# A change to a kernel

A Trainium2 kernel in raw Bass. Each change is traced through the code before it is run; then its result is given, and at the end why.

## The inputs

From the reference program:

~~~python
kernel_name = 'mk_xattn_seq_d4_seqx_r8_2d4f05'
~~~

The reference program's inputs, by name, type and shape:

~~~text
x: float32 [8, 256, 128]
ctx_768: float32 [8, 64, 96]
L0_xattn_wq1: float32 [128, 1024]
L0_xattn_wk1: float32 [128, 1024]
L0_xattn_wv1: float32 [128, 1024]
L0_xattn_wo1: float32 [1024, 128]
L0_xattn_bo1: float32 [128]
L0_xattn_wq2: float32 [128, 1024]
L0_xattn_wk2: float32 [96, 1024]
L0_xattn_wv2: float32 [96, 1024]
L0_xattn_wo2: float32 [1024, 128]
L0_xattn_bo2: float32 [128]
L0_xattn_w_ff1: float32 [128, 1024]
L0_xattn_b_ff1: float32 [1024]
L0_xattn_w_ff2: float32 [512, 128]
L0_xattn_b_ff2: float32 [128]
L0_xattn_g1: float32 [128]
L0_xattn_b1: float32 [128]
L0_xattn_g2: float32 [128]
L0_xattn_b2: float32 [128]
L0_xattn_g3: float32 [128]
L0_xattn_b3: float32 [128]
L1_xattn_Wq: float32 [128, 128]
L1_xattn_Wk: float32 [128, 96]
L1_xattn_Wv: float32 [128, 96]
L1_xattn_Wo: float32 [128, 128]
L1_xattn_bo: float32 [128]
L2_xattn_pre_w1: float32 [96, 128]
L2_xattn_pre_w2: float32 [128, 128]
L2_xattn_norm_w: float32 [4, 128]
L2_xattn_in_proj_w: float32 [4, 512, 128]
L2_xattn_conv_w: float32 [4, 256, 4]
L2_xattn_conv_b: float32 [4, 256]
L2_xattn_x_proj_w: float32 [4, 40, 256]
L2_xattn_dt_proj_w: float32 [4, 256, 8]
L2_xattn_dt_proj_b: float32 [4, 256]
L2_xattn_A_log: float32 [4, 256, 16]
L2_xattn_D_param: float32 [4, 256]
L2_xattn_out_proj_w: float32 [4, 128, 256]
L2_xattn_final_norm_w: float32 [128]
L3_xattn_ln1_g: float32 [128]
L3_xattn_ln1_b: float32 [128]
L3_xattn_ln2_g: float32 [128]
L3_xattn_ln2_b: float32 [128]
L3_xattn_ln3_g: float32 [128]
L3_xattn_ln3_b: float32 [128]
L3_xattn_Wq1: float32 [128, 1024]
L3_xattn_Wk1: float32 [128, 1024]
L3_xattn_Wv1: float32 [128, 1024]
L3_xattn_Wo1: float32 [1024, 128]
L3_xattn_bo1: float32 [128]
L3_xattn_Wq2: float32 [128, 1024]
L3_xattn_Wk2: float32 [96, 1024]
L3_xattn_Wv2: float32 [96, 1024]
L3_xattn_Wo2: float32 [1024, 128]
L3_xattn_bo2: float32 [128]
L3_xattn_Wff1: float32 [128, 1024]
L3_xattn_bff1: float32 [1024]
L3_xattn_Wff2: float32 [512, 128]
L3_xattn_bff2: float32 [128]
~~~

## The kernel

This version passes the check below. Parts that the changes do not touch are left out, as marked.

~~~python
from contextlib import ExitStack
import concourse.bass as bass
from concourse import mybir
F32 = mybir.dt.float32
F32R = mybir.dt.float32r
ALU = mybir.AluOpType
ACT = mybir.ActivationFunctionType
AX = mybir.AxisListType
P = 128
BATCH, TOKENS, DIM = 8, 256, 128
CTX, CTX_DIM = 64, 96
SEQ = CTX + TOKENS
HEADS = 16
PAIRS = HEADS // 2
FF = 512
STATES, DT_RANK, CONV = 16, 8, 4
LAYERS = 4
EPS = 1e-5
BANK = 512
ARENA = 19203 + 640
QUADS = HEADS // 4
STEPS = 2 * QUADS
W_DT, W_X_COLS = 192, 448
V_ALOG, V_CONVB, V_D, V_NORM, V_COLS = 0, 32, 34, 36, 37
DEEP = 4
SPLIT = 14
def program(nc, ins, out):
    ctx = ExitStack()
    with ctx:
        def sb(name, shape, dt=F32):
            return ctx.enter_context(nc.sbuf_tensor(name, shape, dt))
        def sem(name):
            return ctx.enter_context(nc.semaphore(name))
        resid = sb("resid", [P, BATCH, SEQ])
        mean_w = sb("mean_w", [P, P])
        ident = sb("ident", [P, P])
        sel = sb("sel", [P, 32, P], F32R)
        ctxT = sb("ctxT", [CTX_DIM, BATCH * CTX])
        small = sb("small", [P, 64])
        wk1 = sb("wk1", [P, PAIRS, P])
        bq1 = sb("bq1", [P, PAIRS, 2 * P])
        wv1 = sb("wv1", [P, 2 * BANK])
        wo1 = sb("wo1", [P, PAIRS, P])
        wk2 = sb("wk2", [P, PAIRS, CTX_DIM])
        bq2 = sb("bq2", [P, PAIRS, 2 * P])
# ... lines 46 to 60 left out
        m1 = sb("m1", [P, HEADS, P])
# ... lines 62 to 67 left out
            def __init__(self):
                self.at = 0
            def take(self, cols, parts=P):
                a = arena[0:parts, self.at:self.at + cols]
                self.at += cols
                assert self.at <= ARENA, self.at
                return a
        ps = ctx.enter_context(nc.psum_tensor("ps", [P, 8, BANK], F32))
        def phase(name, signals):
            return {x: sem(f"{name}_{x}") for x in signals.split()}
        ld = phase("ld", "x0 x1 x2 x3 self0 cross0 ff0 small pre cross1 self3 cross3 ff3 mvec out")
        const = phase("const", "pool mean ident sel")
        SELF = ("fold_full fold_free xb kq kq0 kq1 s_full max exp rinv scaled misc_full misc_free "
                "pt_full0 pt_full1 pt_free0 pt_free1 av ot fold_done spare_full spare_free")
        CROSS = ("foldm_full foldm_a foldm_d kx_full kx_a kx_d ctxb v_full v_free xb s_full max sub exp sum rinv scaled "
                 "pt_full0 pt_full1 pt_free0 pt_free1 y_full resid")
        FFN = "g_full a_full gelu ff y_full resid"
        LN = "mean cent sq var lnv rstd xhat done"
        ph = {}
        def instances(name, signals, who):
            sems = phase(name, signals)
            for k, (n, folds) in enumerate(who):
                ph[n] = dict(first=(k == 0), seqs=BATCH * k, folds=folds, **sems)
        instances("self", SELF, [("self0", 0), ("self3", PAIRS)])
        instances("cross", CROSS, [("cross0", 0), ("cross1", 16), ("cross3", 24)])
        instances("ff", FFN, [("ff0", 0), ("ff3", 0)])
        ln = phase("ln", LN)
        for k, n in enumerate(("ln01", "ln02", "ln03", "ln31", "ln32", "ln33")):
            ph[n] = dict(k=4 * k, ready=(ln["done"], 4 * k + 4), **ln)
        mb = phase("mamba", "pre_full pre_e pre_l pre_s pre_t pre_done raw w_z w_x w_o fold nega0 nega "
                            "sq ms lnv rs hn conv cv xe xc xl xs xi z_full z ze zc zl zg zs xd_full x96 hi x2 "
                            "zdt_full a_cur b_cur abs relu er e l c q s1 s2 dt u bfull cfull da cev dbu h hc yfull y0 yg o_full resid")
        fin = phase("fin", "sq ms lnv rs xn")
        VEC = {"g01": 0, "b01": 1, "g02": 2, "b02": 3, "g03": 4, "b03": 5, "bo01": 6, "bo02": 7, "bf02": 8,
               "g31": 9, "b31": 10, "g32": 11, "b32": 12, "g33": 13, "b33": 14, "bo31": 15, "bo32": 16, "bf32": 17,
               "bo1": 18, "final": 19, "bf01": 20, "bf31": 28}
        def vec(name, n=1, at=0):
            c = VEC[name] + at
            return small[:, c:c + n]
        def tokens(b, n=1):
            if n == 1:
                return resid[:, bass.ds(b, 1), CTX:SEQ].rearrange("p a t -> p (a t)")
            return resid[:, b:b + n, CTX:SEQ]
        block = ctx.enter_context(nc.Block())
        def ln_buffers():
            a = Arena()
            xn = a.take(BATCH * TOKENS).rearrange("p (b t) -> p b t", t=TOKENS)
            cent = a.take(4 * BANK).rearrange("p (c t) -> p c t", t=BANK)
            sq = a.take(4 * BANK).rearrange("p (c t) -> p c t", t=BANK)
            return xn, cent, sq
        def ln_tensor(pe, s, before):
            xn, cent, sq = ln_buffers()
            if before:
                pe.wait_ge(*before)
            for c in range(4):
                if not before:
                    pe.wait_ge(ld[f"x{c}"], 16)
                nc.tensor.matmul(ps[:, c, :], mean_w[:], tokens(2 * c, 2), start=True, stop=True).then_inc(s["mean"], 1)
            for c in range(4):
                pe.wait_ge(s["sq"], s["k"] + c + 1)
                nc.tensor.matmul(ps[:, 4 + c, :], mean_w[:], sq[:, c, :], start=True, stop=True).then_inc(s["var"], 1)
        def ln_scalar(act, s, before=None):
            xn, cent, sq = ln_buffers()
            for c in range(4):
                act.wait_ge(s["cent"], s["k"] + c + 1)
                nc.scalar.activation(sq[:, c, :], cent[:, c, :], ACT.Square).then_inc(s["sq"], 1)
            for c in range(4):
                act.wait_ge(s["var"], s["k"] + c + 1)
                nc.scalar.activation(ps[:, c, :], ps[:, 4 + c, :], ACT.Ln, bias=EPS).then_inc(s["lnv"], 1)
                act.wait_ge(s["lnv"], s["k"] + c + 1)
                nc.scalar.activation(ps[:, c, :], ps[:, c, :], ACT.Exp, scale=-0.5).then_inc(s["rstd"], 1)
        def ln_vector(dve, s, g, b):
            xn, cent, sq = ln_buffers()
            for c in range(4):
                dve.wait_ge(s["mean"], s["k"] + c + 1)
                nc.vector.tensor_tensor(cent[:, c, :].rearrange("p (a t) -> p a t", a=2), tokens(2 * c, 2),
                                        ps[:, c, :].rearrange("p (a t) -> p a t", a=2), ALU.subtract).then_inc(s["cent"], 1)
            for c in range(4):
                dve.wait_ge(s["rstd"], s["k"] + c + 1)
                nc.vector.scalar_tensor_tensor(cent[:, c, :], cent[:, c, :], vec(g), ps[:, c, :], ALU.mult, ALU.mult).then_inc(s["xhat"], 1)
                dve.wait_ge(s["xhat"], s["k"] + c + 1)
                nc.vector.tensor_scalar(xn[:, 2 * c:2 * c + 2, :].rearrange("p a t -> p (a t)"), cent[:, c, :], vec(b), None, ALU.add).then_inc(s["done"], 1)
        def fold_pieces(groups):
            cols = HEADS // groups * P
            return [(g, c) for g in range(groups) for c in range(0, cols, BANK)], min(cols, BANK)
        def fold_tensor(pe, a, b, groups, parts, full, freed, past, k):
            pieces, n = fold_pieces(groups)
            a = a[:].rearrange("p g c -> p (g c)")
            b = b[:].rearrange("p g c -> p (g c)")
            for g, c in pieces:
                if k >= 4:
                    pe.wait_ge(freed[k % 2], past // 2 + (k - 4) // 2 + 1)
                at = g * (HEADS // groups * P) + c
                nc.tensor.matmul(ps[0:parts, k % 4, 0:n], a[:, g * parts:(g + 1) * parts], b[:, at:at + n], start=True, stop=True).then_inc(full, 1)
                k += 1
            return k
        def fold_copy(eng, copy, par, dst, groups, parts, full, freed, past, k, scale):
            pieces, n = fold_pieces(groups)
            dst = dst[:].rearrange("p h c -> p (h c)")
            for g, c in pieces:
                at = g * (HEADS // groups * P) + c
                if k % 2 == par:
                    eng.wait_ge(full, past + k + 1)
                    copy(dst[0:parts, at:at + n], ps[0:parts, k % 4, 0:n], scale).then_inc(freed[par], 1)
                k += 1
            return k
        def act_copy(o, i, scale=1.0):
            return nc.scalar.activation(o, i, ACT.Copy, scale=scale)
        def dve_copy(o, i, scale=1.0):
            return nc.vector.tensor_scalar(o, i, scale, None, ALU.mult) if scale != 1.0 else nc.vector.tensor_copy(o, i)
        def self_buffers():
            a = Arena()
            B = {}
            B["xn"] = a.take(BATCH * TOKENS).rearrange("p (b t) -> p b t", t=TOKENS)
            B["xb"] = a.take(TOKENS)
            B["kx"] = a.take(HEADS * TOKENS).rearrange("p (h t) -> p h t", t=TOKENS)
            B["v"] = a.take(2 * 1024).rearrange("p (j c) -> p j c", j=2)
            B["p"] = a.take(2 * 1024).rearrange("p (s h t) -> p s h t", s=2, t=TOKENS)
            B["pt"] = a.take(4 * 1024).rearrange("p (s h j t) -> p s h j t", s=2, h=4, j=2)
            B["ot"] = a.take(PAIRS * TOKENS).rearrange("p (g t) -> p g t", t=TOKENS)
            B["max"] = a.take(8).rearrange("p (s h) -> p s h", s=2)
            B["sum"] = a.take(8).rearrange("p (s h) -> p s h", s=2)
            B["rinv"] = a.take(8).rearrange("p (s h) -> p s h", s=2)
            return B
        MISC, SPARE = 6, 3
        def self_loop(eng, body):
            with eng.Fori(0, BATCH - 1) as b:
                body(b, True)
            body(BATCH - 1, False)
        def self_tensor(pe, s, lnp, weights):
            B = self_buffers()
            pe.wait_ge(*weights)
            pe.wait_ge(*lnp["ready"])
            fold_tensor(pe, wk1, bq1, PAIRS, P, s["fold_full"], (s["fold_free"], s["fold_done"]), s["folds"], 0)
            pe.wait_ge(s["fold_free"], s["folds"] // 2 + 4)
            pe.wait_ge(s["fold_done"], s["folds"] // 2 + 4)
            xb, kx, v, p, pt, ot = (B[n] for n in ("xb", "kx", "v", "p", "pt", "ot"))
            def keys(b, h, where):
                return nc.tensor.matmul(where, m1[:, h, :], B["xn"][:, bass.ds(b, 1), :].rearrange("p a t -> p (a t)"), start=True, stop=True)
            def first_keys(b, t):
                pe.wait_ge(s["exp"], (b + s["seqs"]) * STEPS + (STEPS - 1 + t))
                for h in range(4 * t, 4 * t + 4):
                    mm = keys(b, h, ps[:, h // 2, (h % 2) * TOKENS:(h % 2 + 1) * TOKENS])
                mm.then_inc(s["kq"], 1)
            def body(b, follow):
                nb = b + s["seqs"]
                def misc(k):
                    pe.wait_ge(s["misc_free"], nb * MISC + (k + 1))
                    return ps[:, 7, :], s["misc_full"]
                def spare(k):
                    if k == 0:
                        pe.wait_ge(s["ot"], nb * QUADS + 1)
                    pe.wait_ge(s["spare_free"], nb * SPARE + (k + 1))
                    return ps[:, 6, :], s["spare_full"]
                def value(k, place):
                    where, full = place
                    j, c = divmod(k, 2)
                    nc.tensor.matmul(where, xb[:, j * P:(j + 1) * P], wv1[:, c * BANK:(c + 1) * BANK], start=True, stop=True).then_inc(full, 1)
                def keys_late(k, place):
                    where, full = place
                    h = 2 * k
                    keys(b, h, where[:, 0:TOKENS])
                    keys(b, h + 1, where[:, TOKENS:BANK]).then_inc(full, 1)
                def scores(st):
                    q, t = divmod(st, 2)
                    if st >= 2:
                        pe.wait_ge(s["exp"], nb * STEPS + (STEPS + st - 1))
                    for i in range(2):
                        h = 4 * q + 2 * i
                        mm = nc.tensor.matmul(ps[:, 2 * t + i, :], xb[:, t * P:(t + 1) * P], kx[:, h:h + 2, :], start=True, stop=True)
                    mm.then_inc(s["s_full"], 1)
                def transposes(st):
                    q, t = divmod(st, 2)
                    pe.wait_ge(s["scaled"], nb * STEPS + (st + 1))
                    for f, (full, freed) in enumerate(((s["pt_full0"], s["pt_free0"]), (s["pt_full1"], s["pt_free1"]))):
                        pe.wait_ge(freed, nb * STEPS + (st + 1))
                        for i in range(2):
                            for j in range(2):
                                c = (2 * i + j) * P
                                mm = nc.tensor.transpose(ps[:, 4 + f, c:c + P], p[:, t, 2 * f + i, j * P:(j + 1) * P], ident[:])
                        mm.then_inc(full, 1)
                def head_outputs(q):
                    pe.wait_ge(s["pt_free0"], nb * STEPS + (2 * q + 3))
                    pe.wait_ge(s["pt_free1"], nb * STEPS + (2 * q + 3))
                    pe.wait_ge(s["ot"], nb * QUADS + (q + 1))
                    for g in range(2):
                        for j in range(2):
                            for o in range(2):
                                h = 4 * q + 2 * g + o
                                mm = nc.tensor.matmul(ps[64 * o:64 * o + 64, 6, g * TOKENS:(g + 1) * TOKENS], v[:, j, h * 64:(h + 1) * 64],
                                                      pt[:, q % 2, 2 * g + o, j, :], start=(j == 0), stop=(j == 1), skip_group_check=True)
                    mm.then_inc(s["av"], 1)
                pe.wait_ge(s["xb"], nb + 1)
                value(0, misc(0))
                value(1, spare(0))
                pe.wait_ge(s["kq0"], nb + 1)
                scores(0)
                pe.wait_ge(s["kq1"], nb + 1)
                scores(1)
                value(2, misc(1))
                value(3, spare(1))
                keys_late(4, misc(2))
                keys_late(5, spare(2))
                for st in range(STEPS):
                    if st == 2:
                        pe.wait_ge(s["spare_free"], nb * SPARE + 4)
                    if st == 4:
                        pe.wait_ge(s["misc_free"], nb * MISC + 6)
                    if st + 2 < STEPS:
# ... lines 277 to 279 left out
                    if follow and st == STEPS - 2:
                        first_keys(b + 1, 0)
                    transposes(st)
                    if st % 2 == 0 and st:
                        head_outputs(st // 2 - 1)
                head_outputs(QUADS - 1)
                if follow:
                    first_keys(b + 1, 1)
                pe.wait_ge(s["ot"], nb * QUADS + (QUADS + 1))
                where, full = misc(5)
                for g in range(PAIRS):
                    mm = nc.tensor.matmul(where[:, 0:TOKENS], wo1[:, g, :], ot[:, g, :], start=(g == 0), stop=(g == PAIRS - 1))
                mm.then_inc(full, 1)
            first_keys(0, 0)
            first_keys(0, 1)
            self_loop(pe, body)
        def self_scalar(act, s, lnp):
            B = self_buffers()
            fold_copy(act, act_copy, 0, m1, PAIRS, P, s["fold_full"], (s["fold_free"], s["fold_done"]), s["folds"], 0, 0.125)
            if s["first"]:
                act.sem_inc(s["exp"], STEPS)
            kx, v, p, pt = (B[n] for n in ("kx", "v", "p", "pt"))
            def first_keys(nb):
                act.wait_ge(s["kq"], nb * 2 + 1)
                act_copy(kx[:, 0:4, :].rearrange("p h t -> p (h t)"), ps[:, 0:2, :].rearrange("p k c -> p (k c)")).then_inc(s["kq0"], 1)
            def body(b, follow):
                nb = b + s["seqs"]
                def exps(st):
                    q, t = divmod(st, 2)
                    act.wait_ge(s["max"], nb * STEPS + (st + 1))
                    for i in range(4):
                        e = nc.scalar.activation(p[:, t, i, :], ps[:, 2 * t + i // 2, (i % 2) * TOKENS:(i % 2 + 1) * TOKENS], ACT.Exp,
                                                 bias=B["max"][:, t, i:i + 1], accum_out=B["sum"][:, t, i:i + 1])
                    e.then_inc(s["exp"], 1)
                def keys_late(k, use):
                    act.wait_ge(s["misc_full"], nb * MISC + (use + 1))
                    act_copy(kx[:, 2 * k:2 * k + 2, :].rearrange("p h t -> p (h t)"), ps[:, 7, :]).then_inc(s["misc_free"], 1)
                def value(j):
                    act.wait_ge(s["spare_full"], nb * SPARE + (j + 1))
                    act_copy(v[:, j, BANK:2 * BANK], ps[:, 6, :]).then_inc(s["spare_free"], 1)
                def turn(st):
                    q, t = divmod(st, 2)
                    act.wait_ge(s["pt_full1"], nb * STEPS + (st + 1))
                    act_copy(pt[:, q % 2, 2:4, :, t * P:(t + 1) * P], ps[:, 5, :].rearrange("p (i j t) -> p i j t", i=2, j=2)).then_inc(s["pt_free1"], 1)
                value(0)
                exps(0)
                exps(1)
                value(1)
                keys_late(4, 2)
                for st in range(STEPS):
                    if follow and st == STEPS - 1:
                        first_keys(nb + 1)
                    turn(st)
                    if st == 1:
                        keys_late(6, 3)
                    if st + 2 < STEPS:
                        exps(st + 2)
            first_keys(s["seqs"])
            self_loop(act, body)
        def self_vector(dve, s, bias):
            B = self_buffers()
            fold_copy(dve, dve_copy, 1, m1, PAIRS, P, s["fold_full"], (s["fold_free"], s["fold_done"]), s["folds"], 0, 0.125)
            for c in (s["misc_free"], s["spare_free"], s["pt_free0"], s["pt_free1"], s["ot"]) if s["first"] else ():
                dve.sem_inc(c, 1)
            kx, v, p, pt, ot = (B[n] for n in ("kx", "v", "p", "pt", "ot"))
            def first_keys(nb):
                dve.wait_ge(s["kq"], nb * 2 + 2)
                dve_copy(kx[:, 4:8, :].rearrange("p h t -> p (h t)"), ps[:, 2:4, :].rearrange("p k c -> p (k c)")).then_inc(s["kq1"], 1)
            def body(b, follow):
                nb = b + s["seqs"]
                def misc(k):
                    dve.wait_ge(s["misc_full"], nb * MISC + (k + 1))
                def maxima(st):
                    q, t = divmod(st, 2)
                    dve.wait_ge(s["s_full"], nb * STEPS + (st + 1))
                    nc.vector.tensor_reduce(B["max"][:, t, :], ps[:, 2 * t:2 * t + 2, :].rearrange("p k (h t) -> p (k h) t", h=2),
                                            AX.X, ALU.max, negate=True).then_inc(s["max"], 1)
                def inverse(st):
                    t = st % 2
                    dve.wait_ge(s["exp"], nb * STEPS + (STEPS + st + 1))
                    nc.vector.reciprocal(B["rinv"][:, t, :], B["sum"][:, t, :]).then_inc(s["rinv"], 1)
                def turn(st):
                    q, t = divmod(st, 2)
                    dve.wait_ge(s["pt_full0"], nb * STEPS + (st + 1))
                    dve_copy(pt[:, q % 2, 0:2, :, t * P:(t + 1) * P], ps[:, 4, :].rearrange("p (i j t) -> p i j t", i=2, j=2)).then_inc(s["pt_free0"], 1)
                def outputs(q):
                    dve.wait_ge(s["av"], nb * QUADS + (q + 1))
                    dve_copy(ot[:, 2 * q:2 * q + 2, :].rearrange("p g t -> p (g t)"), ps[:, 6, :]).then_inc(s["ot"], 1)
                misc(0)
                dve_copy(v[:, 0, 0:BANK], ps[:, 7, :]).then_inc(s["misc_free"], 1)
                maxima(0)
                maxima(1)
                misc(1)
                dve_copy(v[:, 1, 0:BANK], ps[:, 7, :]).then_inc(s["misc_free"], 1)
                inverse(0)
                dve.wait_ge(s["spare_full"], nb * SPARE + 3)
                dve_copy(kx[:, 10:12, :].rearrange("p h t -> p (h t)"), ps[:, 6, :]).then_inc(s["spare_free"], 1)
                inverse(1)
                for st in range(STEPS):
                    if st + 2 < STEPS:
                        maxima(st + 2)
                    turn(st)
                    if st == 2:
                        misc(4)
                        dve_copy(kx[:, 14:16, :].rearrange("p h t -> p (h t)"), ps[:, 7, :]).then_inc(s["misc_free"], 1)
                    if st + 2 < STEPS:
                        inverse(st + 2)
                    if st % 2 == 0 and st:
                        outputs(st // 2 - 1)
                outputs(QUADS - 1)
                if follow:
                    first_keys(nb + 1)
                misc(5)
                nc.vector.scalar_tensor_tensor(tokens(b), ps[:, 7, 0:TOKENS], vec(bias), tokens(b), ALU.add, ALU.add).then_inc(s["misc_free"], 1)
            first_keys(s["seqs"])
            self_loop(dve, body)
        def self_pool(pool, s, lnp):
            B = self_buffers()
            xn, xb, p = B["xn"], B["xb"], B["p"]
            pool.wait_ge(*lnp["ready"])
            with pool.Fori(0, BATCH) as b:
                nb = b + s["seqs"]
                nc.gpsimd.tensor_copy(xb, xn[:, bass.ds(b, 1), :].rearrange("p a t -> p (a t)")).then_inc(s["xb"], 1)
                for st in range(STEPS):
                    t = st % 2
                    pool.wait_ge(s["rinv"], nb * STEPS + (st + 1))
                    nc.gpsimd.tensor_tensor(p[:, t, :, :], p[:, t, :, :], B["rinv"][:, t, :].unsqueeze(2).to_broadcast([P, 4, TOKENS]),
                                            ALU.mult).then_inc(s["scaled"], 1)
        def cross_buffers():
            a = Arena()
            B = {}
# ... lines 411 to 421 left out
        def cross_loop(eng, body):
            with eng.Fori(0, BATCH // 2 - 1) as q:
                for j in range(2):
                    body(q * 2 + j, j, 2)
            for j in range(2):
                body(BATCH - 2 + j, j, 1 - j)
        def cross_tensor(pe, s, groups, before, weights):
            B = cross_buffers()
# ... lines 430 to 432 left out
            n = fold_tensor(pe, wv2, bo2, groups, CTX_DIM, s["foldm_full"], (s["foldm_a"], s["foldm_d"]), s["folds"], k)
            pe.wait_ge(s["foldm_a"], (s["folds"] + n) // 2)
            pe.wait_ge(s["foldm_d"], (s["folds"] + n) // 2)
            for h in range(HEADS):
                if h >= 4:
                    pe.wait_ge(s["kx_a"] if h % 2 == 0 else s["kx_d"], s["seqs"] + (h - 4) // 2 + 1)
                nc.tensor.matmul(ps[:, h % 4, :], m2[:, h, :], ctxT[:], start=True, stop=True).then_inc(s["kx_full"], 1)
            pe.wait_ge(s["kx_a"], s["seqs"] + HEADS // 2)
            pe.wait_ge(s["kx_d"], s["seqs"] + HEADS // 2)
            vo = vo2[:].rearrange("p (g o) c -> p g o c", o=2)
            xb, kx, v, p, pt, ctxb = (B[n] for n in ("xb", "kx", "v", "p", "pt", "ctxb"))
            def scores(b, r):
                nb = b + s["seqs"]
                pe.wait_ge(s["xb"], nb + 1)
                for t in range(2):
                    pe.wait_ge(s["sub"], nb * 2 + (t + 1))
                    for i in range(2):
                        mm = nc.tensor.matmul(ps[:, 2 * t + i, :], xb[:, r, t * P:(t + 1) * P], kx[:, 8 * i:8 * i + 8, bass.ds(b * CTX, CTX)], start=True, stop=True)
                    mm.then_inc(s["s_full"], 1)
            def body(b, r, follow):
                nb = b + s["seqs"]
                pe.wait_ge(s["ctxb"], nb + 1)
                for k in range(2):
                    pe.wait_ge(s["v_free"], nb * 2 + (k + 1))
                    for o in range(2):
                        mm = nc.tensor.matmul(ps[64 * o:64 * o + 64, 7, :], ctxb[:, r, :], vo[:, 4 * k:4 * k + 4, o, :], start=True, stop=True, skip_group_check=True)
                    mm.then_inc(s["v_full"], 1)
                for t in range(2):
                    pe.wait_ge(s["scaled"], nb * 2 + (t + 1))
                    for f, (full, freed) in enumerate(((s["pt_full0"], s["pt_free0"]), (s["pt_full1"], s["pt_free1"]))):
                        pe.wait_ge(freed, nb * 2 + (t + 1))
                        for i in range(4):
                            g = 4 * f + i
                            mm = nc.tensor.transpose(ps[:, 4 + f, i * P:(i + 1) * P], p[:, r, t, 2 * g:2 * g + 2, :].rearrange("p h j -> p (h j)"), ident[:])
                        mm.then_inc(full, 1)
                if follow == 2:
                    scores(b + 2, r)
# ... lines 470 to 473 left out
                for g in range(PAIRS):
                    mm = nc.tensor.matmul(ps[:, 6, 0:TOKENS], v[:, g, :], pt[:, g, :], start=(g == 0), stop=(g == PAIRS - 1))
                mm.then_inc(s["y_full"], 1)
            scores(0, 0)
            scores(1, 1)
            cross_loop(pe, body)
        def cross_scalar(act, s, groups, scale):
            B = cross_buffers()
            k = fold_copy(act, act_copy, 0, m2, groups, CTX_DIM, s["foldm_full"], (s["foldm_a"], s["foldm_d"]), s["folds"], 0, scale)
            fold_copy(act, act_copy, 0, vo2, groups, CTX_DIM, s["foldm_full"], (s["foldm_a"], s["foldm_d"]), s["folds"], k, 1.0)
            for h in range(0, HEADS, 2):
                act.wait_ge(s["kx_full"], 2 * s["seqs"] + h + 1)
                act_copy(B["kx"][:, h, :], ps[:, h % 4, :]).then_inc(s["kx_a"], 1)
            def exps(b, r, t):
                nb = b + s["seqs"]
                act.wait_ge(s["sub"], nb * 2 + (t + 3))
                e = B["p"][:, r, t, :, :].rearrange("p h j -> p (h j)")
                nc.scalar.activation(e, e, ACT.Exp).then_inc(s["exp"], 1)
            def body(b, r, follow):
                nb = b + s["seqs"]
                for k in range(2):
                    act.wait_ge(s["v_full"], nb * 2 + (k + 1))
                    act_copy(B["v"][:, 4 * k:4 * k + 4, :].rearrange("p g c -> p (g c)"), ps[:, 7, :]).then_inc(s["v_free"], 1)
                for t in range(2):
                    act.wait_ge(s["pt_full1"], nb * 2 + (t + 1))
                    act_copy(B["pt"][:, 4:8, t * P:(t + 1) * P], ps[:, 5, :].rearrange("p (g t) -> p g t", g=4)).then_inc(s["pt_free1"], 1)
                    if follow:
                        exps(b + 1, 1 - r, t)
# ... lines 502 to 504 left out
        def cross_vector(dve, s, groups, scale, bias):
            B = cross_buffers()
            k = fold_copy(dve, dve_copy, 1, m2, groups, CTX_DIM, s["foldm_full"], (s["foldm_a"], s["foldm_d"]), s["folds"], 0, scale)
            fold_copy(dve, dve_copy, 1, vo2, groups, CTX_DIM, s["foldm_full"], (s["foldm_a"], s["foldm_d"]), s["folds"], k, 1.0)
            for h in range(1, HEADS, 2):
                dve.wait_ge(s["kx_full"], 2 * s["seqs"] + h + 1)
                dve_copy(B["kx"][:, h, :], ps[:, h % 4, :]).then_inc(s["kx_d"], 1)
            for c, n in ((s["v_free"], 1), (s["sub"], 2), (s["pt_free0"], 1), (s["pt_free1"], 1), (s["resid"], 1)) if s["first"] else ():
                dve.sem_inc(c, n)
            p, pt, mx, sm, ri = (B[n] for n in ("p", "pt", "max", "sum", "rinv"))
            def shift(b, r, t):
                nb = b + s["seqs"]
                sc = ps[:, 2 * t:2 * t + 2, :].rearrange("p k (h j) -> p (k h) j", j=CTX)
                dve.wait_ge(s["s_full"], nb * 2 + (t + 1))
                nc.vector.tensor_reduce(mx[:, t, :], sc, AX.X, ALU.max).then_inc(s["max"], 1)
                dve.wait_ge(s["max"], nb * 2 + (t + 1))
                nc.vector.tensor_tensor(p[:, r, t, :, :], sc, mx[:, t, :].unsqueeze(2).to_broadcast([P, HEADS, CTX]), ALU.subtract).then_inc(s["sub"], 1)
            def inverse(b, r, t):
                nb = b + s["seqs"]
                dve.wait_ge(s["exp"], nb * 2 + (t + 1))
                nc.vector.tensor_reduce(sm[:, t, :], p[:, r, t, :, :], AX.X, ALU.add).then_inc(s["sum"], 1)
                dve.wait_ge(s["sum"], nb * 2 + (t + 1))
                nc.vector.reciprocal(ri[:, t, :], sm[:, t, :]).then_inc(s["rinv"], 1)
            def body(b, r, follow):
                nb = b + s["seqs"]
                for t in range(2):
                    if follow:
                        shift(b + 1, 1 - r, t)
                    dve.wait_ge(s["pt_full0"], nb * 2 + (t + 1))
                    dve_copy(pt[:, 0:4, t * P:(t + 1) * P], ps[:, 4, :].rearrange("p (g t) -> p g t", g=4)).then_inc(s["pt_free0"], 1)
                if follow:
                    inverse(b + 1, 1 - r, 0)
                    inverse(b + 1, 1 - r, 1)
                dve.wait_ge(s["y_full"], nb + 1)
                nc.vector.scalar_tensor_tensor(tokens(b), ps[:, 6, 0:TOKENS], vec(bias), tokens(b), ALU.add, ALU.add).then_inc(s["resid"], 1)
# ... lines 540 to 544 left out
        def xn_source(b):
            return cross_buffers()["xn"][:, bass.ds(b, 1), :].rearrange("p a t -> p (a t)")
        def cross_pool(pool, s, source, ready):
            B = cross_buffers()
            def stationary(b, r):
                nc.gpsimd.tensor_copy(B["xb"][:, r, :], source(b)).then_inc(s["xb"], 1)
                nc.gpsimd.tensor_copy(B["ctxb"][:, r, :], ctxT[:, bass.ds(b * CTX, CTX)]).then_inc(s["ctxb"], 1)
            def body(b, r, follow):
                nb = b + s["seqs"]
                for t in range(2):
                    pool.wait_ge(s["rinv"], nb * 2 + (t + 1))
                    p = B["p"][:, r, t, :, :]
                    nc.gpsimd.tensor_tensor(p, p, B["rinv"][:, t, :].unsqueeze(2).to_broadcast([P, HEADS, CTX]), ALU.mult).then_inc(s["scaled"], 1)
                if follow == 2:
                    pool.wait_ge(s["v_full"], nb * 2 + 2)
                    stationary(b + 2, r)
# ... lines 561 to 565 left out
        def ff_buffers():
            a = Arena()
            xn = a.take(BATCH * TOKENS).rearrange("p (b t) -> p b t", t=TOKENS)
            gel = a.take(4 * TOKENS).rearrange("p (m t) -> p m t", t=TOKENS)
            prod = a.take(4 * TOKENS).rearrange("p (m t) -> p m t", t=TOKENS)
            return xn, gel, prod
        def ff_tensor(pe, s, lnp, weights):
# ... lines 573 to 575 left out
            with pe.Fori(0, BATCH) as b:
                nb = b + s["seqs"]
                x_dyn = xn[:, bass.ds(b, 1), :].rearrange("p a t -> p (a t)")
                for m in range(4):
                    pe.wait_ge(s["gelu"], nb * 4 + (m + 1))
                    nc.tensor.matmul(ps[:, m, 0:TOKENS], wf1[:, FF + m * P:FF + (m + 1) * P], x_dyn, start=True, stop=True).then_inc(s["g_full"], 1)
                for m in range(4):
                    pe.wait_ge(s["ff"], nb * 4 + (2 * (m // 2) + 2))
# ... lines 584 to 586 left out
                for m in range(4):
                    pe.wait_ge(s["ff"], nb * 4 + (m + 5))
                    mm = nc.tensor.matmul(ps[:, 6, 0:TOKENS], wf2[:, m, :], prod[:, m, :], start=(m == 0), stop=(m == 3))
                mm.then_inc(s["y_full"], 1)
        def ff_scalar(act, s, lnp, bias):
            xn, gel, prod = ff_buffers()
            act.wait_ge(*lnp["ready"])
            if s["first"]:
                act.sem_inc(s["gelu"], 4)
            with act.Fori(0, BATCH) as b:
                nb = b + s["seqs"]
                for m in range(4):
                    act.wait_ge(s["g_full"], nb * 4 + (m + 1))
                    act.wait_ge(s["ff"], nb * 4 + (m + 1))
                    nc.scalar.activation(gel[:, m, :], ps[:, m, 0:TOKENS], ACT.Gelu, bias=vec(bias, 1, 4 + m)).then_inc(s["gelu"], 1)
# ... lines 602 to 616 left out
        def mamba_buffers():
            a = Arena()
            B = {}
            def two(name, sets=1):
                B[name] = a.take(sets * 2 * SEQ).rearrange("p (s i t) -> p s i t", s=sets, i=2)
# ... lines 622 to 634 left out
        def whole(t, k=0):
            return t[:, k, :, :].rearrange("p i t -> p (i t)")
        s = mb
        PREV = (ph["cross1"]["resid"], 2 * BATCH + 1)
# ... lines 639 to 643 left out
        def layer_vector(l, c, n=1):
            return mvec[:, bass.ds(l * V_COLS + c, n)]
        def slot_of(b):
            return resid[:, bass.ds(b, 1), :].rearrange("p a t -> p (a t)")
# ... lines 648 to 661 left out
            def layer(l, last):
                with eng.Fori(0, BATCH // 2 - 1) as q:
                    turn(l, q * 2, 0, None)
                    turn(l, q * 2 + 1, 1, None)
                turn(l, BATCH - 2, 0, -2 if last else 2)
                turn(l, BATCH - 1, 1, -1 if last else 1)
# ... lines 668 to 673 left out
        def mamba_tensor(pe):
            B = mamba_buffers()
            pe.wait_ge(ld["pre"], 32)
            pe.wait_ge(*PREV)
            nc.tensor.matmul(ps[:, 6, :], pre1[:], ctxT[:], start=True, stop=True).then_inc(s["pre_full"], 1)
            pe.wait_ge(s["pre_t"], 1)
            nc.tensor.matmul(ps[:, 7, :], pre2[:], B["pe"], start=True, stop=True).then_inc(s["pre_full"], 1)
            def front(n, g, l, p):
                if n == 0:
                    pe.wait_ge(s["sq"], g + 1)
                    pe.wait_ge(s["resid"], g + (BATCH - 2))
                    nc.tensor.matmul(ps_front, mean_w[:], B["sq"], start=True, stop=True).then_inc(s["ms"], 1)
                if n in (2, 4):
                    i = (n - 2) // 2
# ... lines 688 to 692 left out
                    for k in range(CONV):
                        mm = nc.tensor.matmul(ps_front, conv_w[:, k, i * P:(i + 1) * P], B["hn"][:, k:k + SEQ], start=(k == 0), stop=(k == CONV - 1))
                    mm.then_inc(s["conv"], 1)
                if n in (6, 7):
                    i = n - 6
# ... lines 698 to 700 left out
                    else:
                        pe.wait_ge(s["z"], g * 2 + 1)
                    nc.tensor.matmul(ps_front, w_z[:, i * P:(i + 1) * P], B["hn"][:, CONV - 1:], start=True, stop=True).then_inc(s["z_full"], 1)
                if n == 8:
                    pe.wait_ge(s["w_x"], l * 16 + 16)
                    pe.wait_ge(s["z"], g * 2 + 2)
                    pe.wait_ge(s["xi"], g + 1)
                    for i in range(2):
                        mm = nc.tensor.matmul(ps_front[0:96, :], w_x[:, 96 * i:96 * (i + 1)], B["xi"][:, p, i, :], start=(i == 0), stop=(i == 1))
                    mm.then_inc(s["xd_full"], 1)
                if n in (9, 10):
                    i = n - 9
                    if i == 0:
                        pe.wait_ge(s["x96"], g + 1)
                    else:
                        pe.wait_ge(s["relu"], g * 2 + 1)
                    nc.tensor.matmul(ps_front, w_x[:, W_DT + i * P:W_DT + (i + 1) * P], B["x96"], start=True, stop=True).then_inc(s["zdt_full"], 1)
            def broadcast_b(n, g, p):
                if n == 0:
                    pe.wait_ge(s["x2"], g + 1)
                pe.wait_ge(s["dbu"], g * STATES + (n + 1))
                nc.tensor.matmul(ps_b[n % 2], sel[0:96, n, :], x2[0:96, p, :], start=True, stop=True).then_inc(s["bfull"], 1)
            def broadcast_c(n, g, p):
                pe.wait_ge(s["cev"], g * STATES + (n + 1))
                nc.tensor.matmul(ps_c, sel[0:96, STATES + n, :], x2[0:96, p, :], start=True, stop=True).then_inc(s["cfull"], 1)
            def reduce(n, g):
                if n == 0:
                    pe.wait_ge(s["y0"], g * 2 + 2)
                pe.wait_ge(s["hc"], g * STATES + (n + DEEP + 1))
                for i in range(2):
                    mm = nc.tensor.matmul(ps_y[:, i, :], ident[:], B["hc"][:, n % DEEP, i, :], start=(n == 0), stop=(n == STATES - 1), skip_group_check=True)
                mm.then_inc(s["yfull"], 1)
            def back(n, g, l, more):
                if n < 2:
                    reduce(STATES - 2 + n, g)
                if n == 12:
                    pe.wait_ge(s["w_o"], l * 16 + 16)
                    pe.wait_ge(s["yg"], g + 1)
                    if more:
                        pe.wait_ge(s["relu"], g * 2 + 6)
                    for i in range(2):
                        mm = nc.tensor.matmul(ps_front, w_o[:, i * P:(i + 1) * P], B["y"][:, 0, i, :], start=(i == 0), stop=(i == 1))
                    mm.then_inc(s["o_full"], 1)
            def states(lo, hi, g, l, p, before, ahead):
                for n in range(lo, hi):
# ... lines 746 to 760 left out
        def mamba_scalar(act):
            B = mamba_buffers()
# ... lines 763 to 822 left out
            def decay(n, g, p):
                if n == 0:
                    act.wait_ge(s["a_cur"], g + 1)
                    act.wait_ge(s["dt"], g + 1)
                act.wait_ge(s["h"], g * STATES + (n + 1))
                for i in range(2):
                    e = nc.scalar.activation(B["da"][:, n % DEEP, i, 1:SEQ], B["dt"][:, p, i, 1:SEQ], ACT.Exp, scale=nega_cur[:, p, i * STATES + n:i * STATES + n + 1])
                e.then_inc(s["da"], 1)
# ... lines 831 to 844 left out
        def mamba_vector(dve):
            B = mamba_buffers()
# ... lines 847 to 897 left out
            def back(n, g, l, p, slot):
                if n == 2:
                    dve.wait_ge(s["yfull"], g * STATES + (STATES + DEEP))
                    for i in range(2):
                        nc.vector.scalar_tensor_tensor(B["y"][:, 0, i, :], B["xi"][:, p, i, :], layer_vector(l, V_D + i), ps_y[:, i, :], ALU.mult, ALU.add)\
                            .then_inc(s["y0"], 1)
                if n == 13:
                    dve.wait_ge(s["o_full"], g + 1)
                    nc.vector.tensor_tensor(slot_of(slot), slot_of(slot), ps_front, ALU.add).then_inc(s["resid"], 1)
# ... lines 907 to 924 left out
        def mamba_pool(pool):
            B = mamba_buffers()
            for c, n in ((s["hc"], DEEP), (s["yfull"], DEEP), (s["cev"], 1)):
                pool.sem_inc(c, n)
            def fold(l, first=False):
                if not first:
                    pool.wait_ge(s["conv"], l * 2 * BATCH)
                pool.wait_ge(s["raw"], l * 32 + 32)
                nc.gpsimd.tensor_tensor(conv_w[:], raw_taps, raw_w.unsqueeze(1).to_broadcast([P, CONV, 2 * P]), ALU.mult).then_inc(s["fold"], 1)
            def front(n, g, l, p, slot):
                if n == 12:
                    pool.wait_ge(s["relu"], g * 2 + 2)
                    pool.wait_ge(s["e"], g + 1)
                    nc.gpsimd.tensor_tensor(whole(B["r"]), whole(B["r"]), whole(B["ex"]), ALU.add).then_inc(s["er"], 1)
                if n == 15:
                    pool.wait_ge(s["zg"], g + 1)
                    nc.gpsimd.tensor_tensor(whole(B["zs"], p), whole(B["zs"], p), whole(B["ez"]), ALU.mult).then_inc(s["zs"], 1)
            def back(n, g, p):
                if n == 3:
                    pool.wait_ge(s["y0"], g * 2 + 4)
                    pool.wait_ge(s["zs"], g + 1)
                    nc.gpsimd.tensor_tensor(whole(B["y"]), whole(B["y"]), whole(B["zs"], p), ALU.mult).then_inc(s["yg"], 1)
            def states(lo, hi, g, l, p, before, ahead):
                for n in range(lo, hi):
                    if before is not None:
                        back(n, before[0], (p + 1) % 2)
                    if g is not None:
                        pool.wait_ge(s["h"], g * STATES + (n + DEEP + 1))
                        pool.wait_ge(s["cev"], g * STATES + (n + 2))
                        pool.wait_ge(s["yfull"], g * STATES + (n + 1))
                        nc.gpsimd.tensor_tensor(B["hc"][:, n % DEEP], B["h"][:, n % DEEP], B["csb"][:, n % DEEP:n % DEEP + 1, :].to_broadcast([P, 2, SEQ]),
                                                ALU.mult).then_inc(s["hc"], 1)
                    if ahead is not None:
                        front(n, ahead[0], ahead[1], (p + 1) % 2, ahead[2])
# ... lines 959 to 961 left out
        DONE = (mb["resid"], (LAYERS + 1) * BATCH)
        def final_tensor(pe):
            sq = arena[:, 0:4 * BANK].rearrange("p (c t) -> p c t", t=BANK)
            for c in range(4):
                pe.wait_ge(fin["sq"], c + 1)
                nc.tensor.matmul(ps[:, c, :], mean_w[:], sq[:, c, :], start=True, stop=True).then_inc(fin["ms"], 1)
        def final_scalar(act):
            sq = arena[:, 0:4 * BANK].rearrange("p (c t) -> p c t", t=BANK)
            act.wait_ge(*DONE)
            for c in range(4):
                nc.scalar.activation(sq[:, c, :].rearrange("p (a t) -> p a t", a=2), tokens(2 * c, 2), ACT.Square).then_inc(fin["sq"], 1)
            for c in range(4):
                act.wait_ge(fin["ms"], c + 1)
                nc.scalar.activation(ps[:, 4 + c, :], ps[:, c, :], ACT.Ln, bias=EPS).then_inc(fin["lnv"], 1)
                act.wait_ge(fin["lnv"], c + 1)
                nc.scalar.activation(ps[:, 4 + c, :], ps[:, 4 + c, :], ACT.Exp, scale=-0.5).then_inc(fin["rs"], 1)
        def final_vector(dve):
            for c in range(4):
                dve.wait_ge(fin["rs"], c + 1)
                nc.vector.scalar_tensor_tensor(tokens(2 * c, 2), tokens(2 * c, 2), vec("final"), ps[:, 4 + c, :].rearrange("p (a t) -> p a t", a=2),
                                               ALU.mult, ALU.mult).then_inc(fin["xn"], 1)
        self0, cross0, ff0, cross1 = ph["self0"], ph["cross0"], ph["ff0"], ph["cross1"]
        self3, cross3, ff3 = ph["self3"], ph["cross3"], ph["ff3"]
        def self_done(s):
            return s["misc_free"], (s["seqs"] + BATCH) * MISC + 1
        def resid_done(s):
            return s["resid"], s["seqs"] + BATCH + 1
# ... lines 989 to 1017 left out
            def raw_weights(l):
                sp.dma_start(raw_w, ins["mraw"][bass.ds(l, 1), :, :].rearrange("a p c -> p (a c)")).then_inc(mb["raw"], 16)
                sp.dma_start(raw_taps.rearrange("p k c -> p (k c)"), ins["mtaps"][bass.ds(l, 1), :].rearrange("a c -> (a c)").partition_broadcast(P)).then_inc(mb["raw"], 16)
            def layer_weights(dst, n, l, signal):
                sp.dma_start(dst[:], ins[n][bass.ds(l, 1), :, :].rearrange("a p c -> p (a c)")).then_inc(signal, 16)
# ... lines 1023 to 1119 left out
def _layouts(i):
    import numpy as np
    f = {k: np.asarray(v) for k, v in i.items()}
    def rows(w, d):
        return np.ascontiguousarray(w.T.reshape(w.shape[1] // P, P, w.shape[0]).transpose(1, 0, 2))
    def diagonal(w, d):
        n, per = w.shape[0] // P, P // d
        w = w.reshape(n, per, d, w.shape[1])
        r = np.zeros((per, d, n, per, w.shape[3]), w.dtype)
        for o in range(per):
            r[o, :, :, o, :] = w[:, o].transpose(1, 0, 2)
        return np.ascontiguousarray(r.reshape(P, PAIRS, 2 * P))
# ... lines 1132 to 1161 left out
    L = "L2_xattn_"
# ... lines 1163 to 1172 left out
        at, ch = 96 * i, slice(i * P, (i + 1) * P)
# ... lines 1174 to 1185 left out
def kernel(**inputs):
# ... lines 1187 to 1192 left out
    for name, a in _layouts(inputs).items():
        arrays["in_" + name] = a
        aps[name] = nc.dram_tensor("in_" + name, a.shape, mb_.dt.from_np(a.dtype), kind="ExternalInput").ap()
    out = nc.dram_tensor("out", (P, BATCH, TOKENS), F32, kind="ExternalOutput").ap()
# ... lines 1197 to 1200 left out
~~~

## The check

Each version is built for the chip and then run in the instruction-level simulator with its race detector on. The run must end, and the outputs must be finite and agree with the reference within bounds. A version can fail by a data race, a semaphore race, a deadlock, NaN or inf, wrong values, a read of memory that it has not written, or a refusal by the build. The simulator fills memory that was never written with NaN and refuses most reads of bytes that still belong to an earlier tile.

## Change 1, to the kernel above

~~~diff
--- before.py
+++ after.py
@@ -24,6 +24,7 @@
 V_ALOG, V_CONVB, V_D, V_NORM, V_COLS = 0, 32, 34, 36, 37
 DEEP = 4
 SPLIT = 14
+WBANKS = 4
 def program(nc, ins, out):
     ctx = ExitStack()
     with ctx:
@@ -88,7 +89,7 @@
             sems = phase(name, signals)
             for k, (n, folds) in enumerate(who):
                 ph[n] = dict(first=(k == 0), seqs=BATCH * k, folds=folds, **sems)
-        instances("self", SELF, [("self0", 0), ("self3", PAIRS)])
+        instances("self", SELF, [("self0", 0), ("self3", WBANKS)])
         instances("cross", CROSS, [("cross0", 0), ("cross1", 16), ("cross3", 24)])
         instances("ff", FFN, [("ff0", 0), ("ff3", 0)])
         ln = phase("ln", LN)
@@ -198,12 +199,20 @@
             B = self_buffers()
             pe.wait_ge(*weights)
             pe.wait_ge(*lnp["ready"])
-            fold_tensor(pe, wk1, bq1, PAIRS, P, s["fold_full"], (s["fold_free"], s["fold_done"]), s["folds"], 0)
-            pe.wait_ge(s["fold_free"], s["folds"] // 2 + 4)
-            pe.wait_ge(s["fold_done"], s["folds"] // 2 + 4)
+            for k in range(WBANKS):
+                for i in range(4):
+                    g, where = 4 * (k % 2) + i, ps[:, k, i * P:(i + 1) * P]
+                    if k < 2:
+                        mm = nc.tensor.transpose(where, wk1[:, g, :], ident[:])
+                    else:
+                        for o in range(2):
+                            mm = nc.tensor.transpose(where[:, 64 * o:64 * o + 64], bq1[64 * o:64 * o + 64, g, o * P:(o + 1) * P], ident[64 * o:64 * o + 64, 64 * o:64 * o + 64])
+                mm.then_inc(s["fold_full"], 1)
+            pe.wait_ge(s["fold_free"], (s["folds"] + WBANKS) // 2)
+            pe.wait_ge(s["fold_done"], (s["folds"] + WBANKS) // 2)
             xb, kx, v, p, pt, ot = (B[n] for n in ("xb", "kx", "v", "p", "pt", "ot"))
             def keys(b, h, where):
-                return nc.tensor.matmul(where, m1[:, h, :], B["xn"][:, bass.ds(b, 1), :].rearrange("p a t -> p (a t)"), start=True, stop=True)
+                return nc.tensor.matmul(where, m1[:, PAIRS * (h % 2) + h // 2, :], B["xn"][:, bass.ds(b, 1), :].rearrange("p a t -> p (a t)"), start=True, stop=True)
             def first_keys(b, t):
                 pe.wait_ge(s["exp"], (b + s["seqs"]) * STEPS + (STEPS - 1 + t))
                 for h in range(4 * t, 4 * t + 4):
@@ -233,8 +242,10 @@
                     if st >= 2:
                         pe.wait_ge(s["exp"], nb * STEPS + (STEPS + st - 1))
                     for i in range(2):
-                        h = 4 * q + 2 * i
-                        mm = nc.tensor.matmul(ps[:, 2 * t + i, :], xb[:, t * P:(t + 1) * P], kx[:, h:h + 2, :], start=True, stop=True)
+                        g = 2 * q + i
+                        for o in range(2):
+                            rows = slice(64 * o, 64 * o + 64)
+                            mm = nc.tensor.matmul(ps[:, 2 * t + o, i * TOKENS:(i + 1) * TOKENS], kx[rows, 2 * g + 1, t * P:(t + 1) * P], kx[rows, 2 * g, :], start=True, stop=True)
                     mm.then_inc(s["s_full"], 1)
                 def transposes(st):
                     q, t = divmod(st, 2)
@@ -255,7 +266,7 @@
                             for o in range(2):
                                 h = 4 * q + 2 * g + o
                                 mm = nc.tensor.matmul(ps[64 * o:64 * o + 64, 6, g * TOKENS:(g + 1) * TOKENS], v[:, j, h * 64:(h + 1) * 64],
-                                                      pt[:, q % 2, 2 * g + o, j, :], start=(j == 0), stop=(j == 1), skip_group_check=True)
+                                                      pt[:, q % 2, 2 * o + g, j, :], start=(j == 0), stop=(j == 1), skip_group_check=True)
                     mm.then_inc(s["av"], 1)
                 pe.wait_ge(s["xb"], nb + 1)
                 value(0, misc(0))
@@ -295,7 +306,9 @@
             self_loop(pe, body)
         def self_scalar(act, s, lnp):
             B = self_buffers()
-            fold_copy(act, act_copy, 0, m1, PAIRS, P, s["fold_full"], (s["fold_free"], s["fold_done"]), s["folds"], 0, 0.125)
+            for k in (0, 2):
+                act.wait_ge(s["fold_full"], s["folds"] + k + 1)
+                act_copy(m1[:, 4 * k:4 * k + 4, :].rearrange("p h c -> p (h c)"), ps[:, k, :], 1.0 if k < 2 else 0.125).then_inc(s["fold_free"], 1)
             if s["first"]:
                 act.sem_inc(s["exp"], STEPS)
             kx, v, p, pt = (B[n] for n in ("kx", "v", "p", "pt"))
@@ -338,7 +351,9 @@
             self_loop(act, body)
         def self_vector(dve, s, bias):
             B = self_buffers()
-            fold_copy(dve, dve_copy, 1, m1, PAIRS, P, s["fold_full"], (s["fold_free"], s["fold_done"]), s["folds"], 0, 0.125)
+            for k in (1, 3):
+                dve.wait_ge(s["fold_full"], s["folds"] + k + 1)
+                dve_copy(m1[:, 4 * k:4 * k + 4, :].rearrange("p h c -> p (h c)"), ps[:, k, :], 1.0 if k < 2 else 0.125).then_inc(s["fold_done"], 1)
             for c in (s["misc_free"], s["spare_free"], s["pt_free0"], s["pt_free1"], s["ot"]) if s["first"] else ():
                 dve.sem_inc(c, 1)
             kx, v, p, pt, ot = (B[n] for n in ("kx", "v", "p", "pt", "ot"))
~~~

### Trace

1. Hunks in order.
 - `WBANKS = 4`: new constant.
 - `instances("self", ...)`: `folds` of `self3` goes from 8 to 4.
 - `self_tensor` fold: 4 groups of transposes of `wk1` and `bq1` into banks 0-3, with `fold_full`, `fold_free`, `fold_done`.
 - `keys`: new index into `m1`.
 - `scores`: four K=64 matmuls from `kx`, banks `2t` and `2t+1`.
 - `head_outputs`: `pt` index becomes `2 * o + g`.
 - `self_scalar` and `self_vector`: copies of banks 0,2 and 1,3 into `m1`.

2. Fold counts. PE gives one `fold_full` per k. For `self0`, ACT waits 1 and 3 and DVE waits 2 and 4. For `self3` with `folds` 4, they wait 5, 7 and 6, 8. ACT adds 2 to `fold_free` and DVE adds 2 to `fold_done` per instance. PE waits `(0 + 4) // 2` = 2, then `(4 + 4) // 2` = 4. The printed counts agree. Whether an SP line waits on these semaphores with the old total of 4 is in the part left out, so no finding rests on it.

3. Does `m1` hold the right matrices? Old: `m1[h]` = wk_h.T @ wq_h, and `kx` = m1.T @ xn, so scores are xq.T wq.T wk xk. New: entry g of 0..7 is `wk1[:, g, :]` transposed, [input dim, (o d)]. Entries 8..15 are the two diagonal blocks of `bq1`, placed in columns 0-63 and 64-127. The block `bq1[64*o:64*o+64, g, o*P:(o+1)*P]` is where `diagonal` fills `r[o, :, :, o, :]`. The copies go to `4*k`: k=0 to 0..3, k=1 to 4..7, k=2 to 8..11, k=3 to 12..15. Factor 0.125 is on the query half only, so it is applied once. All 16 entries are written.

4. `keys`: h=0 takes entry 0 (K of pair 0), h=1 entry 8 (Q of pair 0), h=6 entry 3, h=15 entry 15. So `kx[:, 2g]` is K and `kx[:, 2g+1]` is Q, with heads on partition halves. In `scores` the stationary operand is Q over `t*P`, K=64 and M=128; the moving operand is K over 256 tokens. The result is [query, key], as before.

5. Could `scores` read an unwritten `kx` slot? For q=0 it reads slots 0..3, for q=1 4..7, for q=3 12..15: `4q` to `4q+3`, the same set as the old `kx[:, h:h + 2, :]`. Scores(0) follows `kq0`, which covers 0:4. Scores(1) and later follow `kq1`, covering 4:8. Scores(4) at st=2 follows `spare_free` at `nb * SPARE + 4`. Slots 8:10 come from ACT's `keys_late(4, 2)`. ACT runs it before `exps(2)`, and scores(4) waits for exp count `STEPS + 3`, which is after `exps(2)`. Slots 12:16 stand behind `misc_free` at `nb * MISC + 6`. This closes. The next sequence's copies of 0:8 come after scores(3), whose exponentials precede them.

6. Head order. Head offset `2g+o` now sits in bank `2t+o`, half g. `exps` takes slot i from bank `i // 2`, half `i % 2`, so the slot is `2o+g`. The maximum over `p (k h)` uses the same order. Transposes keep slots as `2f+i`. `head_outputs` reads `2 * o + g` while `v` uses h = 4q+2g+o; for g=1, o=0 that is slot 1, bank 2t second half, head 4q+2. Correct. Both `pt_free` waits stand before the reads.

7. Row tiles in `scores`. Rows 0-63 and 64-127 are different row tiles and may run together. For t=0, o=0 always writes bank 0 and o=1 always bank 1; for t=1, banks 2 and 3. Each bank is written by one row tile within a step. The increment is on the last matmul, and the Trainium skill's TensorE page says matmuls finish in program order. No conflict.

8. Row tiles in the fold. For k=0,1 the stationary operand `wk1[:, g, :]` covers all 128 rows; one tile, no question. For k=2, i=0 the lines are `transpose(where[:, 64 * o:64 * o + 64], bq1[64 * o:64 * o + 64, ...], ident[64 * o:...])`. With o=0: rows 0-63, bank 2, columns 0-63, partitions 0-127. With o=1: rows 64-127, bank 2, columns 64-127, partitions 0-127. For i=1 the same, columns 128-191 and 192-255; for i=3, 384-447 and 448-511. k=3 repeats it in bank 3. Is anything between the o=0 and o=1 writes? No wait stands inside the loop, and `fold_full` is raised only by the last of eight transposes. The byte ranges are disjoint, but the PSUM page of the Trainium skill states that different row tiles may not access one bank at the same time, that software must synchronise them, and that such writes raise a collision at four or more fp32 columns. Here each is 64 columns over all four quadrants. In-order completion does not separate them, since the TensorE page describes row tiles starting about 4 ns apart.

9. Is the operand form legal otherwise? In [64,128], identity [64,64] on the same partitions, out [128,64] fp32: shapes agree, and start partitions 0 and 64 are allowed. `ident` is first used earlier than before. Its wait is not in the printed part of `self_tensor`; the driver lines are left out, so this stays open without a finding.

10. PE against the copies: ACT reads bank 0 while PE writes bank 1 or later, and ACT's bank 2 read follows count 3. PE does not return to banks 0-3 until both freed counts arrive. `xb` now serves only values, which precede the scores on PE. These close.

11. Weighing. Counts, indices, head order and slot lifetimes hold. The one fault the printed lines show is step 8: adjacent transposes of different row tiles into banks 2 and 3 with nothing ordering them, on every schedule, first met in `self0`'s fold. `scores` gives each row tile its own bank; the fold does not. The remaining doubt is whether the detector treats two TensorE writes to disjoint columns as a bank conflict; if not, the values come out right. The forecast is a PSUM bank conflict, with modest confidence.

Verdict before the run: it fails with a data race (chance of passing: 45 in 100).

### Result

The version failed with a data race.

~~~text
PsumBankConflict: PSUM bank conflict (core 0): PE WRITE(ps) and the earlier PE WRITE(ps) both use PSUM bank 2, partitions 0-31, and nothing orders them: the earlier instruction is PE instruction #17 and engine PE is only synchronized with PE instructions through #8. PSUM collision: two Tensor Engine matmuls from different row tiles (stationary operands at SBUF partitions 0 and 64, tiling mode 64x128) write the same PSUM bank quadrant (partitions 0-127 and 0-127) without ordering. The PE array runs different row tiles of one tiling mode concurrently; on trn2 this is NRT error 1004 (PSUM_COLLISION) at 4 or more fp32 columns per matmul and silently wrong sums at 1-2 columns.
Prior Instruction I-6825 :  PE Matmult out=[dt.float32@ps_set+1024:[[4096, 128], [1, 64]]] in=[dt.float32@ident_set:[[128, 64], [1, 64]], dt.float32@bq1_set:[[2048, 64], [1, 128]]] start_tensor_calc=True stop_tensor_calc=True is_transpose=True tile_size=(64, 128) tile_position=(0, 0) 
Current Instruction I-6826 :  PE Matmult out=[dt.float32@ps_set+1088:[[4096, 128], [1, 64]]] in=[dt.float32@ident_set+8256:[[128, 64], [1, 64]], dt.float32@bq1_set+131200:[[2048, 64], [1, 128]]] start_tensor_calc=True stop_tensor_calc=True is_transpose=True tile_size=(64, 128) tile_position=(64, 0) 
~~~

## Trying a fix

Step 8 found this fault: ps_set+1024 and +1088 are columns 0-63 and 64-127 of bank 2, written by the `k` = 2, `i` = 0 transposes from `bq1` rows 0 and 64. The repair must put both writes on one row tile.

~~~diff
--- before.py
+++ after.py
@@ -207,5 +207,5 @@
                     else:
                         for o in range(2):
-                            mm = nc.tensor.transpose(where[:, 64 * o:64 * o + 64], bq1[64 * o:64 * o + 64, g, o * P:(o + 1) * P], ident[64 * o:64 * o + 64, 64 * o:64 * o + 64])
+                            mm = nc.tensor.matmul(where[:, 64 * o:64 * o + 64], bq1[:, g, o * P:(o + 1) * P], ident[:, 64 * o:64 * o + 64], start=True, stop=True)
                 mm.then_inc(s["fold_full"], 1)
             pe.wait_ge(s["fold_free"], (s["folds"] + WBANKS) // 2)
~~~

Each matmul contracts all 128 rows, and the 64 columns of `ident` select the same `bq1` rows, so values, places and the four `fold_full` counts stay. No 64-row tile writes banks 2 and 3 in the fold. `scores` already keeps one row tile per bank. The new risk is small: a plain product replaces the transpose, over zero rows of `bq1`. A fault in left-out waits on the fold counts could still show. Chance of passing: 86 in 100.

The patched version passed the check.

The pass confirms that one row tile for the `bq1` blocks removes the collision and that the values agree; the patched version was not run on a chip. It cures the fault and adds no wait. It gives up the 64-row transposes, as plain matmuls over 128 rows replace them. "The repair must put both writes on one row tile" is too narrow: separate banks or an ordering would also do. The printed lines show no other place to mend.

## Why change 1 failed

The deciding rule is in the Trainium skill's PSUM page and in the message: different row tiles may not write one bank and quadrant at the same time, even at disjoint columns. Before the change, `fold_tensor` used all 128 rows in each matmul, so there was only one row tile. A run on a chip would be harmed: the PSUM page reports error 1004 for this pattern at four or more columns. This kernel was not run on one.

The trace in hindsight. The forecast was right, and step 8 decided it. The doubt in step 11, whether the detector treats two TensorE writes to disjoint columns as a conflict, is settled: it does when they write one bank and quadrant from different row tiles of one tiling mode and nothing orders them. Step 7's reading of `scores` agrees with the patched version, which keeps those lines. Step 10 is wrong to say that the values precede the scores on PE: `value(2, misc(1))` and `value(3, spare(1))` come after `scores(0)` and `scores(1)`. This does no harm, because they precede the last scores of the sequence, and Pool rewrites `xb` only after a `rinv` wait that follows those scores. Steps 2 and 9 left the SP waits and the wait for `ident` open on left-out lines; the patched version keeps the same counts and still reads `ident` in the fold, and it passed in the simulator.

To carry over. When a matmul or transpose is narrowed to a part of the partitions, list the stationary operand's start partition and the PSUM bank of each neighbour on TensorE. Two different row tiles of one tiling mode into one bank and quadrant need an ordering, or separate banks or quadrants, even where their columns are disjoint.
